# A change to a kernel

A Trainium2 kernel in raw Bass. Each change is traced through the code before it is run; then its result is given, and at the end why.

## The inputs

From the reference program:

~~~python
kernel_name = 'mk_sandwich_d2_jaxref_r8_a190e8'
~~~

The reference program's inputs, by name, type and shape:

~~~text
L0_attn_x: float32 [4, 1024, 128]
L0_attn_norm_w: float32 [128]
L0_attn_norm_b: float32 [128]
L0_attn_qkv_w: float32 [384, 128]
L0_attn_qkv_b: float32 [384]
L0_attn_proj_w: float32 [128, 128]
L0_attn_proj_b: float32 [128]
L0_ffn_w_up: float32 [512, 128]
L0_ffn_w_down: float32 [128, 512]
L1_attn_Wq: float32 [128, 128]
L1_attn_bq: float32 [128]
L1_attn_Wk: float32 [128, 128]
L1_attn_bk: float32 [128]
L1_attn_Wv: float32 [128, 128]
L1_attn_bv: float32 [128]
L1_attn_Wo: float32 [128, 128]
L1_attn_bo: float32 [128]
L1_ffn_Wg: float32 [128, 24]
L1_ffn_W1: float32 [24, 128, 512]
L1_ffn_b1: float32 [24, 512]
L1_ffn_W2: float32 [24, 512, 128]
L1_ffn_b2: float32 [24, 128]
L1_ffn_ln_hid_w: float32 [4, 512]
L1_ffn_ln_hid_b: float32 [4, 512]
L1_ffn_ln_out_w: float32 [128]
L1_ffn_ln_out_b: float32 [128]
~~~

## The kernel

This version passes the check below. Parts that the changes do not touch are left out, as marked.

~~~python
from contextlib import ExitStack
import numpy as np
import concourse.bass as bass
from concourse import mybir
F32 = mybir.dt.float32
BF16 = mybir.dt.bfloat16
I32 = mybir.dt.int32
ALU = mybir.AluOpType
ACT = mybir.ActivationFunctionType
AX = mybir.AxisListType
P = 128
B, L, D = 4, 1024, 128
T = B * L // P
TB = L // P
FF = 512
FC = FF // P
# ... lines 17 to 22 left out
class Chain:
    def __init__(self, engine, sem):
        self.engine, self.sem, self.n = engine, sem, 0
    def mark(self, op):
        op.then_inc(self.sem, 1)
        self.n += 1
        return op
    def wait(self):
        self.engine.wait_ge(self.sem, self.n)
# ... lines 32 to 56 left out
def first_attention(nc, R, A):
    with ExitStack() as ctx:
        sb = lambda n, s, d=F32: ctx.enter_context(nc.sbuf_tensor(n, s, d))
        pb = lambda n: ctx.enter_context(nc.psum_tensor(n, [P, 512], F32))
        used = []
        sem = lambda n: used.append(ctx.enter_context(nc.semaphore(n))) or used[-1]
# ... lines 63 to 83 left out
        up, dn, pk = sb("a_up", [P, FF]), sb("a_dn", [P, FF]), sb("a_pk", [P, FF])
# ... lines 85 to 90 left out
        x_in = [sem(f"x_in{b}") for b in range(B)]
        w_in = sem("w_in")
        ident_done, ones_done = sem("ident_done"), sem("ones_done")
        var_done, std_done, z_done = sem("var_done"), sem("std_done"), sem("z_done")
        folded, bias_mm = sem("folded"), sem("bias_mm")
        zt_mm, zt_done, g_mm, g_done = sem("zt_mm"), sem("zt_done"), sem("g_mm"), sem("g_done")
        r_mm, r_done, b_read = sem("r_mm"), sem("r_done"), sem("b_read")
        t1_mm, t1_done, s_mm, nm_done, exp_done, w_done = (sem(n) for n in (
            "t1_mm", "t1_done", "s_mm", "nm_done", "exp_done", "w_done"))
        m_mm, m_done, n_mm, n_done = sem("m_mm"), sem("m_done"), sem("n_mm"), sem("n_done")
        o_mm, o_read, abs_done, abs_mm = sem("o_mm"), sem("o_read"), sem("abs_done"), sem("abs_mm")
        r_ready, ln_done, nmr_done, y_done = sem("r_ready"), sem("ln_done"), sem("nmr_done"), sem("y_done")
        vs, ps = sem("a_vec"), sem("a_pool")
# ... lines 104 to 110 left out
        def _(act):
# ... lines 112 to 115 left out
            act.dma_start(up[:], A["w_up"]).then_inc(w_in, 16)
            act.dma_start(dn[:], A["w_down"]).then_inc(w_in, 16)
            for b in range(B):
# ... lines 119 to 121 left out
                nc.scalar.activation(r2[:, tb], v128[:, tb], ACT.Sqrt, bias=R["c_eps2"],
                                     scale=(1.0 + EPS) / D).then_inc(std_done, 1)
# ... lines 124 to 130 left out
            def std(b):
                tb = slice(b * TB, (b + 1) * TB)
                act.wait_ge(var_done, B + b + 1)
                nc.scalar.activation(r1[:, tb], v128[:, tb], ACT.Sqrt, bias=R["c_eps"],
                                     scale=1.0 / D).then_inc(std_done, 1)
            def normed(b):
                act.wait_ge(nmr_done, b + 1)
                for t in range(b * TB, (b + 1) * TB):
                    y = nc.scalar.activation(Y[:, t, :], Y[:, t, :], ACT.Identity, bias=nmr[:, t:t + 1],
                                             scale=r1[:, t:t + 1])
                y.then_inc(y_done, 1)
            std(0)
            for b in range(B):
                if b + 1 < B:
                    std(b + 1)
                if b < B - 1:
                    normed(b)
# ... lines 148 to 170 left out
        def _(v):
            c = Chain(v, vs)
            def fold_weights():
# ... lines 174 to 176 left out
                c.mark(nc.vector.tensor_reduce(ab[:, 0:1], up[:], AX.X, ALU.add, apply_absolute_value=True))
# ... lines 178 to 185 left out
            def thresholds():
                v.wait_ge(abs_mm, 1)
                c.mark(nc.vector.tensor_scalar(thr[:, 0:2], pM[:, 0:2], 0.5 / (D * FF), None, ALU.mult))
                c.mark(nc.vector.tensor_scalar(thr[:, 2:4], pM[:, 0:2], -0.5 / (D * FF), None, ALU.mult))
            def ternary():
                for w, out, k in ((up, R["up_t"], 0), (dn, R["down_t"], 1)):
# ... lines 192 to 199 left out
            def normed(b):
                tb = slice(b * TB, (b + 1) * TB)
                v.wait_ge(std_done, b + 1)
                c.mark(nc.vector.reciprocal(r2[:, tb], r2[:, tb]))
                nc.vector.reciprocal(r1[:, tb], r1[:, tb]).then_inc(r_ready, 1)
                c.wait()
                for t in range(b * TB, (b + 1) * TB):
                    z = nc.vector.tensor_scalar(Z[:, t, 0:D], X[:, t, :], mean[:, t:t + 1], r2[:, t:t + 1],
                                                ALU.subtract, ALU.mult)
                    if t % TB == TB - 1:
                        z.then_inc(z_done, 1)
# ... lines 211 to 232 left out
            def scales(b):
                tb = slice(b * TB, (b + 1) * TB)
                v.wait_ge(std_done, B + b + 1)
# ... lines 236 to 241 left out
            for b in range(B):
# ... lines 243 to 245 left out
                normed(b)
# ... lines 247 to 367 left out
def feed_forward(nc, R, A):
    with ExitStack() as ctx:
        sb = lambda n, s, d=F32: ctx.enter_context(nc.sbuf_tensor(n, s, d))
        pb = lambda n: ctx.enter_context(nc.psum_tensor(n, [P, 512], F32))
        used = []
        sem = lambda n: used.append(ctx.enter_context(nc.semaphore(n))) or used[-1]
# ... lines 374 to 376 left out
        H = sb("f_h", [P, 2, FC, CH])
        SQ = sb("f_sq", [P, 3, FC, CH])
        O = sb("f_o", [P, T, D])
# ... lines 380 to 386 left out
        var_done, std_done, z_done, zt_mm, zt_done = (sem(n) for n in (
            "var_done", "std_done", "z_done", "zt_mm", "zt_done"))
        up_mm, h_done, sq_done, down_mm, o_read = (sem(n) for n in (
            "up_mm", "h_done", "sq_done", "down_mm", "o_read"))
        s_done, rms_done, u_done = sem("s_done"), sem("rms_done"), sem("u_done")
        sqs_done, sum_mm, q_read, scale_done, u2_done = (sem(n) for n in (
            "sqs_done", "sum_mm", "q_read", "scale_done", "u2_done"))
        vs, ps = sem("f_vec"), sem("f_pool")
        block = ctx.enter_context(nc.Block())
        @block.scalar
        def _(act):
            def std(b):
# ... lines 399 to 401 left out
                nc.scalar.activation(r2[:, tb], v128[:, tb], ACT.Sqrt, scale=1.0 / D).then_inc(std_done, 1)
# ... lines 403 to 405 left out
            def deviations(part, ts):
                act.wait_ge(s_done, 2 * part + 1)
                nc.scalar.activation(q1[:, ts], ssq[:, ts], ACT.Sqrt, scale=1.0 / FF).then_inc(rms_done, 1)
# ... lines 409 to 414 left out
            for k in range(NCH):
# ... lines 416 to 419 left out
                if k >= 2:
                    act.wait_ge(down_mm, k - 1)
                    act.wait_ge(sq_done, FC * (k - 1))
                for f in range(FC):
                    act.wait_ge(up_mm, FC * k + f + 1)
                    nc.scalar.activation(H[:, k % 2, f, :], pU[f % 2][:], ACT.Gelu).then_inc(h_done, 1)
            act.wait_ge(scale_done, 1)
            for t in range(2 * TB):
                u = nc.scalar.activation(Z[:, t, :], O[:, t, :], ACT.Identity, bias=nmr[:, t:t + 1],
# ... lines 429 to 433 left out
        def _(pool):
            clear_semaphores(pool, R)
            for k in range(NCH):
                pool.wait_ge(sq_done, FC * (k + 1))
# ... lines 438 to 451 left out
        def _(v):
# ... lines 453 to 458 left out
            def normed(b):
                tb = slice(b * TB, (b + 1) * TB)
                v.wait_ge(std_done, b + 1)
                c.run(nc.vector.reciprocal(r1[:, tb], r1[:, tb]))
                c.run(nc.vector.tensor_tensor(r2[:, tb], r2[:, tb], r1[:, tb], ALU.mult))
                c.run(nc.vector.tensor_scalar(r2[:, tb], r2[:, tb], 1e-8, None, ALU.add))
                c.run(nc.vector.reciprocal(r2[:, tb], r2[:, tb]))
                c.run(nc.vector.tensor_tensor(r1[:, tb], r2[:, tb], r1[:, tb], ALU.mult))
                for t in range(b * TB, (b + 1) * TB):
                    z = nc.vector.tensor_scalar(Z[:, t, :], X[:, t, :], mean[:, t:t + 1], r1[:, t:t + 1],
                                                ALU.subtract, ALU.mult)
                    if t % TB == TB - 1:
                        z.then_inc(z_done, 1)
            def squares(k):
                for f in range(FC):
                    v.wait_ge(h_done, FC * k + f + 1)
                    if k >= 3 and f == 0:
                        v.wait_ge(sum_mm, k - 2)
                    nc.vector.tensor_tensor(SQ[:, k % 3, f, :], H[:, k % 2, f, :], H[:, k % 2, f, :],
                                            ALU.mult).then_inc(sq_done, 1)
            def outputs(k):
                ts = slice(4 * k, 4 * k + 4)
                v.wait_ge(down_mm, k + 1)
                nc.vector.tensor_copy(O[:, ts, :], pD[k % 2][:].rearrange("p (t d) -> p t d", t=4)).then_inc(o_read, 1)
# ... lines 483 to 485 left out
                for t in range(4 * k, 4 * k + 4):
                    c.mark(nc.vector.bn_stats(st[:, t, :], O[:, t, :]))
# ... lines 488 to 502 left out
            def output_normed(b):
                for t in range(b * TB, (b + 1) * TB):
                    u = nc.vector.tensor_scalar(Z[:, t, :], O[:, t, :], mean2[:, t:t + 1], q1[:, t:t + 1],
# ... lines 506 to 508 left out
            normed(0)
            for b in range(1, B):
                stats(b)
            for k in range(NCH):
                if k % 2 == 0 and k // 2 + 1 < B:
                    normed(k // 2 + 1)
# ... lines 515 to 527 left out
        def _(pe):
# ... lines 529 to 536 left out
            def up(k):
                pe.wait_ge(zt_done, k + 1)
                for f in range(FC):
                    n = FC * k + f
                    if n >= 2:
                        pe.wait_ge(h_done, n - 1)
                    mm(pU[f % 2][:], R["up_t"][:, f * P:(f + 1) * P], ZT[:, k * CH:(k + 1) * CH],
                       start=True, stop=True).then_inc(up_mm, 1)
            def down(k):
                pe.wait_ge(h_done, FC * (k + 1))
                if k >= 2:
                    pe.wait_ge(o_read, k - 1)
                for j in range(4):
                    for f in range(FC):
                        last = mm(pD[k % 2][:, j * P:(j + 1) * P], H[:, k % 2, f, j * P:(j + 1) * P],
                                  R["down_t"][:, f * P:(f + 1) * P], start=f == 0, stop=f == FC - 1)
# ... lines 553 to 562 left out
            for k in range(NCH):
                if k + 1 < NCH:
                    transposes(k + 1)
                up(k)
# ... lines 567 to 583 left out
def second_projections(nc, R, A, S):
    with ExitStack() as ctx:
        sb = lambda n, s, d=F32: ctx.enter_context(nc.sbuf_tensor(n, s, d))
        pb = lambda n: ctx.enter_context(nc.psum_tensor(n, [P, 512], F32))
        used = []
        sem = lambda n: used.append(ctx.enter_context(nc.semaphore(n))) or used[-1]
# ... lines 590 to 613 left out
        (w_in, var_done, std_done, z_done, zt_mm, zt_done, ab_mm, ab_read, q_done, hi_done, r_done, mid_done,
         lo_done, sq_done, n_mm, n_read, v_mm, v_read, m2_done, sh_done, m_done, pad_done, pad_out, pad_in, sh_out,
         ok_done, ok_mm) = (sem("b_" + n) for n in (
             "w_in", "var_done", "std_done", "z_done", "zt_mm", "zt_done", "ab_mm", "ab_read", "q_done", "hi_done",
             "r_done", "mid_done", "lo_done", "sq_done", "n_mm", "n_read", "v_mm", "v_read", "m2_done", "sh_done",
             "m_done", "pad_done", "pad_out", "pad_in", "sh_out", "ok_done", "ok_mm"))
        part_out = [sem(f"b_part_out{i}") for i in range(4)]
        vs = sem("b_vec")
# ... lines 622 to 672 left out
        def _(act):
            def std(b):
                tb = slice(b * TB, (b + 1) * TB)
                act.wait_ge(var_done, b + 1)
                nc.scalar.activation(r1[:, tb], v128[:, tb], ACT.Sqrt, bias=R["c_eps"],
                                     scale=1.0 / D).then_inc(std_done, 1)
# ... lines 679 to 693 left out
            for k in range(NCH):
# ... lines 695 to 698 left out
                for w in range(2):
# ... lines 700 to 708 left out
                    nc.scalar.square(sq[:, i % 2, :], q[:, i % 2, :]).then_inc(sq_done, 1)
# ... lines 710 to 718 left out
        def _(pool):
# ... lines 720 to 727 left out
            for i in range(2 * NCH):
                pool.wait_ge(ab_read, 2 * i + 2)
                if i >= 2:
                    pool.wait_ge(sq_done, i - 1)
# ... lines 732 to 738 left out
        def _(v):
# ... lines 740 to 745 left out
            def normed(b):
                tb = slice(b * TB, (b + 1) * TB)
                v.wait_ge(std_done, b + 1)
                c.run(nc.vector.reciprocal(r1[:, tb], r1[:, tb]))
                for t in range(b * TB, (b + 1) * TB):
                    z = nc.vector.tensor_scalar(Z[:, t, :], X[:, t, :], mean[:, t:t + 1], r1[:, t:t + 1],
                                                ALU.subtract, ALU.mult)
                    if t % TB == TB - 1:
                        z.then_inc(z_done, 1)
# ... lines 755 to 790 left out
            normed(0)
# ... lines 792 to 794 left out
            for i in range(2 * NCH):
# ... lines 796 to 803 left out
                if i % 4 == 1 and b < B:
                    normed(b)
# ... lines 806 to 817 left out
        def _(pe):
# ... lines 819 to 826 left out
            def norms(i):
# ... lines 828 to 830 left out
                pe.wait_ge(sq_done, i + 1)
# ... lines 832 to 860 left out
def exact_maxima(nc, R, S):
    with ExitStack() as ctx:
        sb = lambda n, s, d=F32: ctx.enter_context(nc.sbuf_tensor(n, s, d))
        sem = lambda n: ctx.enter_context(nc.semaphore(n))
# ... lines 865 to 870 left out
        qk_in, s_mm, max_done, t_mm, parts_done, shift_out, vs = (sem("m_" + n) for n in (
# ... lines 872 to 928 left out
                        last.then_inc(s_mm, 1)
                    pe.wait_ge(max_done, n * NS + NS)
                    for st in range(TB):
                        last = nc.tensor.transpose(pT[0:4, st * P:(st + 1) * P], mt[:, st, :], R["ident"][:])
                    last.then_inc(t_mm, 1)
HB = 2 * B
HU = NQ
G = HU * TB
NX = 4
TH = TB // 2
LATE = ((6, 0, 0), (8, 1, 0), (22, 2, 1), (25, 3, 1))
GR = 4
GT = T // GR
NE = 24
CAP = -(-2 * GT * P // NE)
ROWS = 96
EB = 4
# ... lines 946 to 959 stand in the diff
def place(stage, h, j):
    n = h * NT + j if stage in "xh" else h * 2 * GT + j
    return FIRST[f"{stage}{n // LENGTH[stage]}"] + n % LENGTH[stage]
def landed(engine, R, k):
    engine.wait_ge(R["landed"][k % FLIGHT], 16 * (k // FLIGHT + 1))
def gather(nc, R, k, dst, rows, idx, op=ALU.bypass):
    if k >= FLIGHT:
        landed(nc.gpsimd, R, k - FLIGHT)
    nc.gpsimd.indirect_dma_start(dst, None, rows, bass.IndirectOffsetOnAxis(ap=idx, axis=0),
                                 compute_op=op).then_inc(R["landed"][k % FLIGHT], 16)
def gather_x(nc, R, n):
    h, eb = n // NB, n % NB
    for j in range(TPB):
        gather(nc, R, place("x", h, TPB * eb + j), R["XS"][n % NXS][:, j, :],
               R["x_tokens"][h // 2].rearrange("t p d -> (t p) d"), R["IDX"][:, h, 0, TPB * eb + j:TPB * eb + j + 1])
class Room:
    def __init__(self, *parts):
# ... lines 977 to 1013 left out
class Choice:
    def __init__(self, nc, v, c, R, W, pair):
        self.nc, self.v, self.c, self.R, self.W, self.pair = nc, v, c, R, W, pair
# ... lines 1017 to 1082 left out
    def map_rows(self, h, bank):
        nc, R, MAP = self.nc, self.R, self.W.MAP
# ... lines 1085 to 1089 left out
        nc.vector.tensor_copy(R["IDX"][0:ROWS, h, :, :].rearrange("p q (e j) -> p q e j", j=TPB), MAP[:, 0:2, :, 0:TPB])
        nc.vector.tensor_copy(R["G128"][0:ROWS, h, :].rearrange("p (e j) -> p e j", j=TPB), MAP[:, 2, :, 0:TPB])
        nc.vector.tensor_copy(R["G96"][0:ROWS, h, :], MAP[:, 2, :, :].rearrange("p e r -> p (e r)"))
    def last_rows(self, h, bank):
        nc, R = self.nc, self.R
        extra = bank[ROWS:P, 0:TPB * 3 * NB].rearrange("p (j q e) -> p q e j", j=TPB, q=3)
        self.v.wait_ge(R["last_mm"], h + 1)
        nc.vector.tensor_copy(R["G128"][ROWS:P, h, :].rearrange("p (e j) -> p e j", j=TPB), extra[:, 2, :, :])
        nc.vector.tensor_copy(R["IDX"][ROWS:P, h, :, :].rearrange("p q (e j) -> p q e j", j=TPB),
# ... lines 1099 to 1114 left out
def last_products(nc, pe, R, W, bank, h):
    pe.wait_ge(R["map_read"], h + 1)
    for j in range(TPB):
# ... lines 1118 to 1120 left out
def late_products(nc, pe, R, OT, k, i, bank):
    if i % 2:
        pe.wait_ge(R["late_read"], k * NX + (i - NX))
    if i == 2:
        pe.wait_ge(R["yb_done"], k)
    for j in range(TH):
        if i % 2 == 0:
            last = nc.tensor.transpose(bank[:, j * P:(j + 1) * P], (R["O"], None, R["SO"])[i][:, j, :], R["ident"][:])
# ... lines 1129 to 1132 left out
    last.then_inc(R["late_mm"], 1)
class LateChain:
    def __init__(self, nc, v, c, R, OT, banks):
        self.nc, self.v, self.c, self.R, self.OT, self.banks = nc, v, c, R, OT, banks
        self.st, self.top, self.ix, self.low, self.LG = (R[n] for n in ("l_st", "l_top", "l_ix", "l_low", "l_lg"))
        self.mean, self.v128, self.r1, self.t1, self.t2 = R["l_small"]
    def read(self, p, i):
        nc, R = self.nc, self.R
        self.v.wait_ge(R["late_mm"], p * NX + (i + 1))
# ... lines 1142 to 1158 left out
    def output_statistics(self, p):
        self.v.wait_ge(self.R["late_read"], p * NX + 2)
# ... lines 1161 to 1173 left out
    def normed(self, p):
        for t in range(TH):
            y = self.nc.vector.tensor_scalar(self.R["SO"][:, t, :], self.R["X"][:, self.tiles(p).start + t, :],
                                             self.mean[:, t:t + 1], self.r1[:, t:t + 1], ALU.subtract, ALU.mult)
        y.then_inc(self.R["yb_done"], 1)
    def choices(self, p):
        nc, c, R = self.nc, self.c, self.R
        self.v.wait_ge(R["late_read"], (p + 1) * NX)
# ... lines 1182 to 1201 left out
def second_scores(nc, R, A, S):
    with ExitStack() as ctx:
        sb = lambda n, s, d=F32: ctx.enter_context(nc.sbuf_tensor(n, s, d))
        sem = lambda n: ctx.enter_context(nc.semaphore(n))
# ... lines 1206 to 1214 left out
        O, W1, W2 = R["O"], R["W1"], R["W2"]
        room = Room(W2[:, EARLY:NE].rearrange("p e c d -> p (e c d)"))
        W = Routes(room, 2)
        bf, bd = room.take(FF + D), room.take(FF + D)
# ... lines 1219 to 1222 left out
        qk_in = [sem(f"qk_in{i}") for i in range(2)]
        scores, exp_done, av_done, v_staged, acc_read, tr_mm, o_done, rec_done = (sem("s_" + n) for n in (
            "scores", "exp_done", "av_done", "v_staged", "acc_read", "tr_mm", "o_done", "rec_done"))
        v_zero, c_done, w_in, b_in, b_done, one_done, split_done = (sem("s_" + n) for n in (
            "v_zero", "c_done", "w_in", "b_in", "b_done", "one_done", "split_done"))
        vs = sem("s_vec")
        block = ctx.enter_context(nc.Block())
        UNROLLED = 5
        def over_halves(engine, half):
# ... lines 1232 to 1234 left out
            for k in range(UNROLLED, HB):
                half(k, False)
        @block.sync
        def _(sp):
# ... lines 1239 to 1245 left out
            for n in range(HB * NQ):
# ... lines 1247 to 1263 left out
        def _(act):
# ... lines 1265 to 1277 left out
            with act.Fori(UNROLLED, HB) as k:
                half(k, False)
        @block.gpsimd
        def _(pool):
# ... lines 1282 to 1316 left out
            for n in range(NXS):
                gather_x(nc, R, n)
                landed(pool, R, place("x", 0, TPB * n + TPB - 1))
        @block.vector
        def _(v):
            c = Chain(v, vs)
            chain = LateChain(nc, v, c, R, OT[:], [pX[0]] * NX)
# ... lines 1324 to 1330 left out
            def centre(w, total):
                n = w.shape[1]
                c.run(nc.vector.tensor_reduce(total, w, AX.X, ALU.add))
                return nc.vector.scalar_tensor_tensor(w, total.unsqueeze(2).broadcast_to([P, n, FF]), -1.0 / FF, w,
                                                      ALU.mult, ALU.add)
            def half(k):
# ... lines 1337 to 1342 left out
                for hu in range(HU):
                    v.wait_ge(av_done, k * G + TB * (hu + 1))
                    nc.vector.tensor_copy(AS[hu % 2][:], acc[hu % 2][:]).then_inc(acc_read, 1)
                    if k * NQ + hu + 2 < HB * NQ:
# ... lines 1347 to 1365 left out
                    nc.vector.tensor_tensor(O[:, :, col:col + 32].rearrange("p t (h e) -> p t h e", h=4),
                                            o[:, :, :, 0:HD], rec[:].unsqueeze(3).broadcast_to([P, 4, 4, HD]),
                                            ALU.mult).then_inc(o_done, 1)
                    if k and hu == 0:
# ... lines 1370 to 1372 left out
                        chain.normed(p)
# ... lines 1374 to 1394 left out
            centre(bf[:, 0:FF].unsqueeze(1), bsum).then_inc(b_done, 1)
            for k in range(HB):
# ... lines 1397 to 1400 left out
        def _(pe):
# ... lines 1402 to 1424 left out
            def transposes(k, first, hu):
                pe.wait_ge(acc_read, k * HU + (hu + 1))
                if hu >= 2 or not first:
                    pe.wait_ge(o_done, k * HU + (hu - 1))
                if hu % 2 == 0 and not first:
                    pe.wait_ge(R["late_read"], k * NX + (hu + 2 - NX))
# ... lines 1431 to 1434 left out
            def routes(k, g):
                bank = pX[1]
                for h, first_step in ((0, 7), (1, 23)):
                    if k == 5 and first_step <= g < first_step + GT:
                        if g == first_step:
                            pe.wait_ge(R["pf_done"], 1)
                            pe.wait_ge(o_done, k * HU + 2 * h)
                        position_products(nc, R, W, bank, h, g - first_step)
                for h, start, first_step in ((0, 6, 23), (1, 7, 7)):
                    if k == start and first_step <= g < first_step + GT:
                        if g == first_step:
                            pe.wait_ge(R["hot_done"], 2 * h + 2)
                            pe.wait_ge(o_done, k * HU + (2, 0)[h])
                        m = 2 * (g - first_step)
                        map_products(nc, R, W, bank, h, range(m, m + 2))
                if (k, g) == (7, 6):
                    pe.wait_ge(o_done, k * HU)
                    last_products(nc, pe, R, W, bank, 0)
                if (k, g) == (7, 23):
                    pe.wait_ge(o_done, k * HU + 2)
# ... lines 1455 to 1467 left out
            def half(k, first):
                unrolled = isinstance(k, int) and k >= UNROLLED
                for g in range(G):
# ... lines 1471 to 1478 left out
                    for step, i, halves in LATE:
                        if g == step and not first:
                            pe.wait_ge(o_done, k * HU + halves)
# ... lines 1482 to 1484 left out
            pe.wait_ge(w_in, 48)
            over_halves(pe, half)
            av(HB - 1, False, G - 2)
            av(HB - 1, False, G - 1)
            routes_read(HB - 1, HU - 1)
            transposes(HB - 1, False, HU - 1)
def token_rows(sp, R, p):
    t = p % B * TH
    sp.wait_ge(R["yb_done"], p + 1)
    sp.dma_start(R["x_tokens"][p // B][t:t + TH].rearrange("t p d -> p t d"), R["SO"][:]).then_inc(R["x_out"], 16)
def expert_layers(nc, R, A, DR):
    with ExitStack() as ctx:
        sb = lambda n, s, d=F32: ctx.enter_context(nc.sbuf_tensor(n, s, d))
        pb = lambda n: ctx.enter_context(nc.psum_tensor(n, [P, 512], F32))
        sem = lambda n: ctx.enter_context(nc.semaphore(n))
        X, ident, W1, W2 = R["X"], R["ident"], R["W1"], R["W2"]
        IDX, G128, G96, take, BS, I3, lnh = R["IDX"], R["G128"], R["G96"], R["take"], R["BS"], R["I3"], R["lnh"]
# ... lines 1502 to 1509 stand in the diff
        Yn = values.rearrange("p (t d) -> p t d", d=D)
        space = Room(values, YA[:].rearrange("p t k d -> p (t k d)"))
        OT = space.take(CH)
        W = Routes(space, 1)
        squares = R["SO"][:].rearrange("p t d -> p (t d)")
        free = R["EX"].rearrange("p h b r e -> p (h b r e)")[:, 0:2 * GT * (NE + 1)]
        lno = free[:, 0:2 * D].rearrange("p (k d) -> p k d", k=2)
        ssq, r1 = (free[:, 2 * D + NT * i:2 * D + NT * (i + 1)] for i in range(2))
        sto = free[:, 292:292 + 6 * GT].rearrange("p (t s) -> p t s", s=6)
        omean, ov, or1, ot1, ot2 = (free[:, 340 + GT * i:340 + GT * (i + 1)] for i in range(5))
        pX, pH, pN = pb("e_px"), [pb("e_ph0"), pb("e_ph1")], [pb("e_pn0"), pb("e_pn1")]
        pY = [pb("e_py0"), pb("e_py1")]
# ... lines 1522 to 1530 stand in the diff
        block = ctx.enter_context(nc.Block())
        NU = GR * NB
        def beside(m):
            h, j = m // NB, m % NB
            if h + 1 == GR or j == NB - 1:
                return range(0)
            n = (h + 1) * NB + j
            return range(n, n + (2 if j == NB - 2 else 1))
        @block.sync
        def _(sp):
            def h_store(n):
                for j in range(TPB):
                    m = n * TPB + j
                    sp.wait_ge(hs_done, m + 1)
                    sp.dma_start(DR["h"][n // NB][m % NT, :, :], HS[:, m % NT, :]).then_inc(h_out[n // NB], 16)
            def y_store(m):
                h, eb = m // NB, m % NB
                sp.wait_ge(ys_done, m + 1)
                sp.dma_start(DR["y"][h][eb * EB:(eb + 1) * EB, :, :].rearrange("e r d -> r e d"), YS[m % 2][:]
                             ).then_inc(ys_out[m % 2], 16)
            def x_store(h, half):
                sp.wait_ge(o_done, 2 * h + half + 1)
                for b in range(2 * half, 2 * half + 2):
                    t = b * TB + 2 * h
                    sp.dma_start(DR["out"][t * P:(t + 2) * P, :].rearrange("(t p) d -> p t d", p=P),
                                 X[:, t:t + 2, :]).then_inc(out_done, 16)
            sp.dma_start(lno, A["ln_out"].partition_broadcast(P)).then_inc(w_in, 16)
            for n in range(NB):
                h_store(n)
                if n == 3:
                    token_rows(sp, R, HB - 1)
            for m in range(NU):
                for n in beside(m):
# ... lines 1564 to 1567 left out
                if m == 3:
                    sp.wait_ge(R["rows_done"], GR)
                    sp.wait_ge(R["x_out"], 16 * HB)
# ... lines 1571 to 1573 left out
                            sp.dma_start(Yn[:, t:t + TH, :], R["x_tokens"][half][b * TH:(b + 1) * TH].rearrange("t p d -> p t d")
                                         ).then_inc(yn_in, 16)
            for h in (2, 3):
                x_store(h, 0)
                x_store(h, 1)
            sp.wait_ge(out_done, 16 * GR * B)
        @block.gpsimd
        def _(pool):
            token_numbers(nc, pool, R, W, 1)
            def inputs(first, end):
                for n in range(first, end):
                    if n % NB == 0 or n == first:
                        pool.wait_ge(R["rows_done"], n // NB + 1)
                    if n == 2 * NB:
                        pool.wait_ge(R["x_out"], 16 * HB)
                    pool.wait_ge(xt_mm, n - NXS + 1)
                    gather_x(nc, R, n)
            def partners(first, end):
# ... lines 1592 to 1599 stand in the diff
                if h >= 1:
                    pool.wait_ge(ya_read, 2 * h + half - 1)
                else:
                    pool.wait_ge(R["rows_done"], GR)
                for i in range(half * GT // 2, (half + 1) * GT // 2):
# ... lines 1605 to 1626 stand in the diff
            partners(17, 18)
            results(0, 1)
            results(1, 0)
            partners(18, 24)
            results(1, 1)
            for h in (2, 3):
                results(h, 0)
                results(h, 1)
        @block.tensor
        def _(pe):
            mm = nc.tensor.matmul
            def x_transposes(n):
                for j in range(TPB):
                    landed(pe, R, place("x", n // NB, n % NB * TPB + j))
                if n >= 1:
                    pe.wait_ge(xt_done, n)
# ... lines 1643 to 1649 stand in the diff
                for j in range(TPB):
                    m = n * TPB + j
                    if m >= 2:
                        pe.wait_ge(hs_done, m - 1)
                    experts = [n % NB * EB + (j if q < 3 else EB - 1) for q in range(4)]
                    for q, e in enumerate(experts):
                        mm(pH[m % 2][32 * q:32 * q + 32, :], XT[n % 2][:, j * P + 32 * q:j * P + 32 * q + 32],
                           W1[:, e, :], start=True, stop=False)
                    for q, e in enumerate(experts):
# ... lines 1659 to 1666 stand in the diff
                    pe.wait_ge(n_done, m + 1)
                if k >= 2:
                    pe.wait_ge(ht_done, k - 1)
                for j in range(TPB):
                    tr = nc.tensor.transpose(pN[k % 2][:, j * P:(j + 1) * P],
                                             HS[:, m % NB * TPB + j, c * P:(c + 1) * P], ident[:])
                tr.then_inc(hn_mm, 1)
            def down(m, c):
                eb, out = m % NB, pY[m % 2]
                if c == 0:
                    if m >= 2:
                        pe.wait_ge(ys_done, m - 1)
                    else:
                        pe.wait_ge(R["pos_read"], GR - 1 + m)
                    for e in range(EB):
                        mm(out[0:ROWS, e * D:(e + 1) * D], I3[:, eb * EB + e:eb * EB + e + 1].broadcast_to([P, ROWS]),
                           BS[:, FF:FF + D], start=e == 0, stop=False, skip_group_check=True)
                pe.wait_ge(ht_done, FC * m + c + 1)
                for e in range(EB):
                    last = mm(out[0:ROWS, e * D:(e + 1) * D], HT[(FC * m + c) % NHT][:, e * ROWS:(e + 1) * ROWS], W2[:, eb * EB + e, c, :],
                              start=False, stop=c == FC - 1, skip_group_check=True)
                last.then_inc(y_mm, 1)
            late = lambda i: late_products(nc, pe, R, OT, HB, i, pN[i % 2])
            late(0)
            x_transposes(0)
            for n in range(NB):
                up(n)
                if n in (0, 3, 4):
                    late({0: 1, 3: 2, 4: 3}[n])
            pe.wait_ge(R["pf_done"], 2)
            for h in (2, 3):
                for i in range(GT):
                    position_products(nc, R, W, pY[h - 2], h, i)
            pe.wait_ge(R["w2_in"], 32)
            for m in range(NU):
                h, j = m // NB, m % NB
                if j == 0:
                    for c in range(FC):
# ... lines 1705 to 1721 stand in the diff
                        pe.wait_ge(R["rows_done"], GR - 1)
                    map_products(nc, R, W, pM, m + 2, range(2 * GT))
                    last_products(nc, pe, R, W, pM, m + 2)
        @block.scalar
        def _(act):
            def xt(n):
                act.wait_ge(xt_mm, n + 1)
                if n >= 2:
                    act.wait_ge(h_mm, TPB * (n - 1))
                nc.scalar.copy(XT[n % 2][:], pX[:, 0:TPB * P]).then_inc(xt_done, 1)
            def hidden(n):
                if n % NB < NB - 1:
                    xt(n + 1)
                for j in range(TPB):
                    m = n * TPB + j
                    act.wait_ge(h_mm, m + 1)
                    if n >= NB and j == 0:
                        act.wait_ge(hn_mm, FC * (n - NB + 1))
                    nc.scalar.activation(HS[:, m % NT, :], pH[m % 2][:], ACT.Copy,
# ... lines 1741 to 1747 stand in the diff
                                         accum_out=ssq[:, t % NT:t % NT + 1]).then_inc(sq_done, 1)
                act.wait_ge(sq_done, TPB * (m + 1))
# ... lines 1750 to 1758 stand in the diff
                        act.wait_ge(y_mm, k - NHT + 1)
                    src = pN[k % 2][:, 0:TPB * P].rearrange("p (j s) -> p j s", j=TPB)
                    for cols, slots in ((slice(0, TPB * ROWS), slice(0, ROWS)), (slice(TPB * ROWS, EB * ROWS), slice(ROWS, P))):
                        r = nc.scalar.activation(HT[k % NHT][:, cols].rearrange("p (j s) -> p j s", j=TPB), src[:, :, slots],
                                                 ACT.Relu, bias=lnh[:, 1, h, c:c + 1], scale=lnh[:, 0, h, c:c + 1])
                    r.then_inc(ht_done, 1)
            xt(0)
            for n in range(NB):
                hidden(n)
            exponents(nc, act, R, 1)
            act.wait_ge(R["late_mm"], HB * NX - 1)
            act.wait_ge(R["x_out"], 16 * HB)
            for h in range(GR):
                m = h * NB
                std(m)
                std(m + 1)
                relu(m)
                if h + 1 < GR:
                    xt(m + NB)
                for j in range(NB - 2):
                    if j < 2:
                        std(m + j + 2)
                    relu(m + j + 1)
                    if 1 <= j <= 2:
# ... lines 1783 to 1792 stand in the diff
                    act.wait_ge(ov_done, 2 * half + n + 1)
                    nc.scalar.activation(or1[:, ts], ov[:, ts], ACT.Sqrt, bias=eps, scale=1.0 / D).then_inc(od_done, 1)
        @block.vector
        def _(v):
            c = Chain(v, vs)
# ... lines 1798 to 1803 stand in the diff
                c.run(nc.vector.reciprocal(r1[:, ts], r1[:, ts]))
                for t in range(ts.start, ts.stop):
                    y = nc.vector.tensor_scalar(HS[:, t, :], HS[:, t, :], r1[:, t:t + 1], None, ALU.mult)
                y.then_inc(n_done, 1)
            def result(m):
                h, eb = m // NB, m % NB
                v.wait_ge(y_mm, FC * (m + 1))
                if m >= 2:
                    v.wait_ge(ys_out[m % 2], 16 * (m // 2))
                nc.vector.tensor_tensor(YS[m % 2][:], pY[m % 2][0:ROWS, :].rearrange("p (e d) -> p e d", e=EB),
                                        G96[0:ROWS, h, eb * EB:(eb + 1) * EB].unsqueeze(2).broadcast_to([ROWS, EB, D]),
                                        ALU.mult).then_inc(ys_done, 1)
            def normalise(h, half, eps):
                tiles = range(half * GT // 2, (half + 1) * GT // 2)
                ts = slice(tiles.start, tiles.stop)
                for i in tiles:
                    c.mark(nc.vector.bn_stats(sto[:, i, :], Yn[:, i // 2 * TB + 2 * h + i % 2, :]))
                c.wait()
                last = finish_stats(nc, c, sto[:, ts, :], omean[:, ts], ov[:, ts], ot1[:, ts], ot2[:, ts], D)
                if h < GR - 1:
                    c.run(last)
                    rsqrt(nc, c, ov[:, ts], or1[:, ts], ot1[:, ts], 1.0 / D, eps)
                else:
                    last.then_inc(ov_done, 1)
                    v.wait_ge(od_done, 2 * half + (1 if eps == LN_EPS else 2))
# ... lines 1829 to 1833 left out
            def output(h, half):
# ... lines 1835 to 1837 left out
                for j in range(GT * half, GT * half + GT):
                    landed(v, R, place("y", h, j))
                c.run(nc.vector.tensor_tensor(y, y, ya[:, :, :, 0, :], ALU.add))
                nc.vector.tensor_tensor(y, y, ya[:, :, :, 1, :], ALU.add).then_inc(ya_read, 1)
                v.wait_ge(ya_read, 2 * h + half + 1)
                normalise(h, half, LN_EPS)
                for k, op in ((0, ALU.mult), (1, ALU.add)):
                    for b in range(2 * half, 2 * half + 2):
                        y = Yn[:, b * TB + 2 * h:b * TB + 2 * h + 2, :]
                        c.mark(nc.vector.tensor_tensor(y, y, lno[:, k:k + 1, :].broadcast_to([P, 2, D]), op))
                    c.wait()
                normalise(h, half, EPS)
                x = group(X[:], h)[:, bs, :, :].rearrange("p b r d -> p b (r d)")
                nc.vector.tensor_tensor(x, x, group(Yn, h)[:, bs, :, :].rearrange("p b r d -> p b (r d)"), ALU.add
                                        ).then_inc(o_done, 1)
            p = HB - 1
            chain.read(p, 0)
            chain.read(p, 1)
            chain.output_statistics(p)
            chain.inverse_deviation()
            chain.output_normed()
            chain.residual(p)
            chain.inverse_deviation()
            chain.normed(p)
# ... lines 1862 to 1881 stand in the diff
            normed(4)
            normed(5)
            for j in range(2, NB):
                result(j)
            v.wait_ge(w_in, 16)
# ... lines 1887 to 1897 stand in the diff
                    output(1, 0)
                for j in range(2, NB):
                    result(m + j)
                    if h == 2 and j in (2, 4):
                        output(0, j // 2 - 1)
                    if h == 3 and j in (2, 4):
                        output(j // 2, 2 - j // 2)
            output(2, 1)
            output(3, 0)
            output(3, 1)
SIGNALS = ("late_mm", "late_read", "yb_done", "x_out", "ex_ready", "ex_done", "pf_done", "pos_mm", "pos_read", "iota_done",
           "tok_done", "hot_done", "map_mm", "map_read", "last_mm", "rows_done", "ln_in", "w2_in")
def build(nc, A, out):
    with ExitStack() as ctx:
        sb = lambda n, s, d=F32: ctx.enter_context(nc.sbuf_tensor(n, s, d))
        consts = sb("consts", [P, 8])
        R = {
# ... lines 1915 to 1917 left out
        with nc.sbuf_tensor("up_t", [P, FF], F32) as R["up_t"], nc.sbuf_tensor("down_t", [P, FF], F32) as R["down_t"]:
# ... lines 1919 to 1929 left out
        R["landed"] = [ctx.enter_context(nc.semaphore(f"landed{i}")) for i in range(FLIGHT)]
        R["W1"], R["W2"] = sb("w_1", [P, NE, FF]), sb("w_2", [P, NE, FC, D])
        R["x_tokens"] = [nc.dram_tensor(f"x_tokens{i}", (T // 2, P, D), F32, kind="Internal").ap() for i in range(2)]
        R["EX"] = sb("gate_exponents", [P, GR, B, 2, NE + 1])[:]
        R["eidx"], R["quarter"] = (sb(n, [P, GR, B, 2, 2])[:] for n in ("experts_chosen", "quarter"))
        R["iota"] = sb("iota", [P, NE])[:]
        R["onesb"], R["before"] = (R["ones"][:, i * P // 2:(i + 1) * P // 2].bitcast(BF16) for i in range(2))
        R["IDX"], R["G128"], R["G96"] = sb("rows_of", [P, GR, 2, NT], I32), sb("gate_of", [P, GR, NT]), sb("gate_96", [P, GR, NE])
        R["take"], R["lnh"] = sb("take", [P, T, 2], I32), sb("ln_hid", [P, 2, GR, FC])
        R["XS"] = [sb(f"x_in{i}", [P, TPB, D]) for i in range(NXS)]
        R["BS"], R["I3"] = sb("bias_split", [P, FF + D], BF16), sb("expert_hot", [P, NE], BF16)
        R["O"], R["SO"] = sb("l_o", [P, TH, D]), sb("l_so", [P, TH, D])
# ... lines 1942 to 1946 left out
        DR = {"out": out,
              "h": [nc.dram_tensor(f"h_rows{h}", (NT, P, FF), F32, kind="Internal").ap() for h in range(GR)],
              "y": [nc.dram_tensor(f"y_rows{h}", (NE, ROWS, D), F32, kind="Internal").ap() for h in range(GR)]}
        second_scores(nc, R, A, S)
        expert_layers(nc, R, A, DR)
def layout(inputs):
    a = {k: np.asarray(v) for k, v in inputs.items()}
    f = lambda z: np.ascontiguousarray(z, dtype=np.float32)
    w, bq = a["L0_attn_qkv_w"], a["L0_attn_qkv_b"]
    got = {
# ... lines 1957 to 1963 left out
        "w_down": f(a["L0_ffn_w_down"].T.reshape(FC, P, D).transpose(1, 0, 2).reshape(P, FF)),
# ... lines 1965 to 1986 left out
    got["b12"] = np.zeros((P, FF + D), np.float32)
# ... lines 1988 to 1990 left out
    got["ln_hid"] = f(ln.reshape(2, GR, FC, P).transpose(3, 0, 1, 2))
    got["ln_out"] = f(np.stack([a["L1_ffn_ln_out_w"], a["L1_ffn_ln_out_b"]]))
    return got
def kernel(**inputs):
# ... lines 1995 to 1997 left out
    arrays = layout(inputs)
# ... lines 1999 to 2004 left out
~~~

## The check

Each version is built for the chip and then run in the instruction-level simulator with its race detector on. The run must end, and the outputs must be finite and agree with the reference within bounds. A version can fail by a data race, a semaphore race, a deadlock, NaN or inf, wrong values, a read of memory that it has not written, or a refusal by the build. The simulator fills memory that was never written with NaN and refuses most reads of bytes that still belong to an earlier tile. The race detector takes semaphore waits and drains, with what follows from them, as order. Queue order serves between TensorE's matmuls and transposes, except in the row-tile case below; on another engine it does not order a compute instruction's write after an earlier compute instruction's read, whatever the distance. It also counts as data races, when nothing orders them, two engines on one PSUM bank and 32-partition quadrant, reads included; two matmuls from different row tiles of one tiling mode into one bank and quadrant; and two Pool instructions in which different Q7 cores both read or both write the same 16 partitions, the cores being counted from each operand's start partition. A wait on an engine's compute instruction covers its earlier compute instructions. Most reads of SBUF or PSUM bytes last written under another tensor's name are refused, padding included.

## Change 1, to the kernel above

~~~diff
--- before.py
+++ after.py
@@ -946,14 +946,15 @@
 NB = NE // EB
 TPB = 3
 NT = NB * TPB
-NXS = 4
+NXS = 3
 FLIGHT = 4
 EARLY = 6
-NHT = 6
-STAGES = ("x0 x1 x2 x3 x4 x5 x6 x7 x8 x9 "
-          "h0 h1 h2 h3 x10 h4 x11 h5 x12 x13 x14 x15 "
-          "h6 h7 h8 h9 x16 h10 x17 h11 x18 x19 y0 x20 x21 "
-          "h12 h13 h14 h15 x22 h16 x23 h17 y1 y2 "
+NHT = 4
+NGA = 3
+STAGES = ("x0 x1 x2 x3 x4 x5 x6 x7 x8 "
+          "h0 h1 h2 x9 h3 x10 h4 x11 h5 x12 x13 x14 "
+          "h6 h7 h8 x15 h9 x16 h10 x17 h11 x18 x19 y0 x20 "
+          "h12 h13 h14 x21 h15 x22 h16 x23 h17 y1 y2 "
           "h18 h19 h20 h21 h22 h23 y3 y4 y5 y6 y7").split()
 LENGTH = {"x": TPB, "h": TPB, "y": GT}
 FIRST = {s: sum(LENGTH[q[0]] for q in STAGES[:i]) for i, s in enumerate(STAGES)}
@@ -1502,8 +1503,8 @@
         XS = R["XS"]
         XT = [sb(f"e_xt{i}", [P, TPB * P]) for i in range(2)]
         HS = sb("e_hs", [P, NT, FF])
-        HT = [sb(f"e_ht{c}", [P, TPB * P])[:] for c in range(NHT - 1)]
-        HT.append(R["O"][:].rearrange("p t d -> p (t d)")[:, 0:TPB * P])
+        HT = [sb(f"e_ht{c}", [P, TPB * P])[:] for c in range(NHT)]
+        GA = [R["O"][:].rearrange("p t d -> p (t d)"), sb("e_ga1", [P, FF])[:], sb("e_ga2", [P, FF])[:]]
         YS = [sb(f"e_ys{i}", [ROWS, EB, D]) for i in range(2)]
         YA = sb("e_ya", [P, GT, 2, D])
         values = R["V"][:].rearrange("p n t e -> p (n t e)")
@@ -1522,9 +1523,9 @@
         pM = pb("e_pm")
         w_in, yn_in = sem("e_w_in"), sem("e_yn_in")
         (xt_mm, xt_done, h_mm, hs_done, n_done, hn_mm, ht_done, y_mm, ys_done, ya_read, o_done,
-         sq_done, std_done, ov_done, od_done, out_done) = (sem("e_" + n) for n in (
+         sq_done, std_done, ov_done, od_done, out_done, add_done) = (sem("e_" + n) for n in (
              "xt_mm", "xt_done", "h_mm", "hs_done", "n_done", "hn_mm", "ht_done", "y_mm", "ys_done",
-             "ya_read", "o_done", "sq_done", "std_done", "ov_done", "od_done", "out_done"))
+             "ya_read", "o_done", "sq_done", "std_done", "ov_done", "od_done", "out_done", "add_done"))
         h_out = [sem(f"e_h_out{h}") for h in range(GR)]
         ys_out = [sem(f"e_ys_out{i}") for i in range(2)]
         vs = sem("e_vec")
@@ -1592,8 +1593,13 @@
                 h = first // NB
                 pool.wait_ge(h_out[h], 16 * NT)
                 for j in range(first % NB * TPB, (end - h * NB) * TPB):
-                    gather(nc, R, place("h", h, j), HS[:, j, :], DR["h"][h].rearrange("t p f -> (t p) f"),
-                           IDX[:, h, 1, j:j + 1], ALU.add)
+                    t = h * NT + j
+                    if t < NGA:
+                        pool.wait_ge(R["late_mm"], HB * NX + 1)
+                    else:
+                        pool.wait_ge(add_done, t - NGA + 1)
+                    gather(nc, R, place("h", h, j), GA[t % NGA], DR["h"][h].rearrange("t p f -> (t p) f"),
+                           IDX[:, h, 1, j:j + 1])
             def results(h, half):
                 for i in range(2):
                     pool.wait_ge(ys_out[i], (h + 1) * NB // 2 * 16)
@@ -1605,22 +1611,28 @@
                     for k in range(2):
                         gather(nc, R, place("y", h, 2 * i + k), YA[:, i, k, :], DR["y"][h].rearrange("e r d -> (e r) d"),
                                take[:, h * GT + i, k:k + 1])
-            inputs(4, 10)
-            partners(0, 4)
+            inputs(3, 9)
+            partners(0, 3)
+            inputs(9, 10)
+            partners(3, 4)
             inputs(10, 11)
             partners(4, 5)
             inputs(11, 12)
             partners(5, 6)
-            inputs(12, 16)
-            partners(6, 10)
+            inputs(12, 15)
+            partners(6, 9)
+            inputs(15, 16)
+            partners(9, 10)
             inputs(16, 17)
             partners(10, 11)
             inputs(17, 18)
             partners(11, 12)
             inputs(18, 20)
             results(0, 0)
-            inputs(20, 22)
-            partners(12, 16)
+            inputs(20, 21)
+            partners(12, 15)
+            inputs(21, 22)
+            partners(15, 16)
             inputs(22, 23)
             partners(16, 17)
             inputs(23, 24)
@@ -1643,7 +1655,7 @@
                 for j in range(TPB):
                     tr = nc.tensor.transpose(pX[:, j * P:(j + 1) * P], XS[n % NXS][:, j, :], ident[:])
                 tr.then_inc(xt_mm, 1)
-            def up(n, then=()):
+            def up(n):
                 if n % NB < NB - 1:
                     x_transposes(n + 1)
                 pe.wait_ge(xt_done, n + 1)
@@ -1659,8 +1671,6 @@
                         last = mm(pH[m % 2][32 * q:32 * q + 32, :], I3[:, e:e + 1].broadcast_to([P, 32]),
                                   BS[:, 0:FF], start=False, stop=True)
                     last.then_inc(h_mm, 1)
-                    for k in then[j:j + 1]:
-                        h_transposes(k // FC, k % FC)
             def h_transposes(m, c):
                 k = FC * m + c
                 if c == 0:
@@ -1705,17 +1715,12 @@
                         h_transposes(m, c)
                     if h + 1 < GR:
                         x_transposes(m + NB)
-                if j == NB - 2 and h + 1 < GR:
-                    h_transposes(m + 1, 0)
-                    h_transposes(m + 1, 1)
-                    up(m + NB, (FC * (m + 1) + 2, FC * (m + 1) + 3))
-                    up(m + NB + 1)
                 for c in range(FC):
                     down(m, c)
-                    if j < NB - 2 or j == NB - 2 and h + 1 == GR:
+                    if j < NB - 1:
                         h_transposes(m + 1, c)
-                if j < NB - 2 and h + 1 < GR:
-                    up(m + NB)
+                for n in beside(m):
+                    up(n)
                 if m < 2:
                     pe.wait_ge(R["hot_done"], 2 * (m + 3))
                     if m:
@@ -1741,7 +1746,7 @@
                                          scale=G128[:, n // NB, m % NT:m % NT + 1]).then_inc(hs_done, 1)
             def std(m):
                 for t in range(m * TPB, (m + 1) * TPB):
-                    landed(act, R, place("h", t // NT, t % NT))
+                    act.wait_ge(add_done, t + 1)
                     if t >= 1:
                         act.wait_ge(sq_done, t)
                     nc.scalar.activation(squares, HS[:, t % NT, :], ACT.Square,
@@ -1750,9 +1755,9 @@
                 ts = slice(m % NB * TPB, (m % NB + 1) * TPB)
                 nc.scalar.activation(r1[:, ts], ssq[:, ts], ACT.Sqrt, bias=R["c_ln_eps"],
                                      scale=1.0 / FF).then_inc(std_done, 1)
-            def relu(m, chunks=range(FC)):
+            def relu(m):
                 h = m // NB
-                for c in chunks:
+                for c in range(FC):
                     k = FC * m + c
                     act.wait_ge(hn_mm, k + 1)
                     if k >= NHT:
@@ -1783,10 +1788,9 @@
                         std(m + j + 3)
                     for n in beside(m + j):
                         hidden(n)
-                relu(m + NB - 1, range(0, 2))
+                relu(m + NB - 1)
                 for n in beside(m + NB - 2):
                     hidden(n)
-                relu(m + NB - 1, range(2, FC))
             for half in range(2):
                 ts = slice(half * GT // 2, (half + 1) * GT // 2)
                 for n, eps in enumerate((R["c_ln_eps"], R["c_eps"])):
@@ -1798,6 +1802,10 @@
             chain = LateChain(nc, v, c, R, OT, [pN[i % 2] for i in range(NX)])
             choice = Choice(nc, v, c, R, W, 1)
             group = lambda ap, h: ap.rearrange("p (b h r) d -> p b h r d", b=B, h=GR)[:, :, h, :, :]
+            def added(m):
+                for t in range(m * TPB, (m + 1) * TPB):
+                    landed(v, R, place("h", t // NT, t % NT))
+                    nc.vector.tensor_tensor(HS[:, t % NT, :], HS[:, t % NT, :], GA[t % NGA], ALU.add).then_inc(add_done, 1)
             def normed(m):
                 ts = slice(m % NB * TPB, (m % NB + 1) * TPB)
                 v.wait_ge(std_done, m + 1)
@@ -1862,20 +1870,26 @@
             chain.read(p, 2)
             chain.read(p, 3)
             chain.choices(p)
+            added(0)
             choice.prefixes()
+            added(1)
             normed(0)
             choice.positions(2, pY[0])
             choice.positions(3, pY[1])
             choice.gates()
+            added(2)
             normed(1)
             choice.values()
+            added(3)
             normed(2)
             choice.spread(2)
             result(0)
             choice.map_rows(2, pM)
             choice.last_rows(2, pM)
+            added(4)
             choice.spread(3)
             normed(3)
+            added(5)
             result(1)
             choice.map_rows(3, pM)
             choice.last_rows(3, pM)
@@ -1887,11 +1901,18 @@
             v.wait_ge(yn_in, 16 * HB)
             for h in range(1, GR):
                 m = h * NB
-                for j in range(3):
-                    normed(m + j)
+                added(m)
+                added(m + 1)
+                normed(m)
+                added(m + 2)
+                normed(m + 1)
+                added(m + 3)
+                normed(m + 2)
                 result(m)
+                added(m + 4)
                 normed(m + 3)
                 result(m + 1)
+                added(m + 5)
                 normed(m + 4)
                 normed(m + 5)
                 if h == 3:
~~~

### Trace

1. The hunks in order:
   - NXS 4 to 3, NHT 6 to 4, NGA = 3, new STAGES order.
   - HT becomes four own buffers. GA is R["O"] plus two [P, FF] buffers.
   - New semaphore `add_done`.
   - `partners` gathers into GA with no accumulate and waits `late_mm` or `add_done`.
   - The Pool call order is recut.
   - PE: `up` loses `then`, the special j == NB-2 branch goes, and `up` follows `down` through `beside(m)`.
   - ACT: `std` waits `add_done`, `relu` is no longer split.
   - DVE: `added(m)` is placed among the other calls.

2. Does the Pool order equal STAGES?
   - The earlier block gathers x0 to x2 (`range(NXS)`). Then come x3–x8, h0–h2, x9, h3, x10, h4, x11, h5, x12–x14, h6–h8, x15, h9, x16, h10, x17, h11, x18, x19, y0, x20, h12–h14, x21, h15, x22, h16, x23, h17, y1, y2, h18–h23, y3, y4–y7.
   - STAGES reads the same, name by name, so `place` names the right gather. Each gather k waits for k-4, so a landed count stands for one gather.

3. XS with three slots: `pool.wait_ge(xt_mm, n - NXS + 1)`. For n = 3 this is 1, for n = 8 it is 6, for n = 23 it is 21. In each case the transposes of block n-3 are done, which are the slot's last reads.

4. HT with four slots: relu k waits `y_mm >= k - NHT + 1`. For k = 4 that is 1, so `down(0,0)` has read slot 0. PE issues `down(m,c)` before `h_transposes(m+1,c)`, so relu(1) c = 0..3 needs y_mm 1..4, each available. The last, k = 95, needs 92 = down(22,3), issued before `h_transposes(23,3)`. No cycle there.

5. Is GA[0] = R["O"] free at the first gather? It is [P, 4*128] = 512 columns, equal to FF.
   - The gather for t = 0 waits `late_mm >= HB*NX+1`, the completion of late(0), which is the printed reader of O. It also waits h_out[0] = 288.
   - The later h_stores sit on sync behind `token_rows(sp, R, HB - 1)`, which waits yb_done, so chain.normed is past too. Late product 3 precedes up(5) on PE, hence also the full h_out[0].
   - Whether left-out lines of `choices` touch O does not show.

6. GA reuse: t = 3 waits add_done 1, t = 71 waits 69, each the add of t-3. The add reads GA after `landed`. All 128 rows are written by the gather before the add, so no NaN is read.

7. HS accesses:
   - The add follows `landed`, which follows h_out of the whole group. So the ACT write (via hs_done) and the store's DMA read are ordered before it.
   - ACT's Square waits `add_done >= t+1`. `normed` waits std_done, which covers both the add and the Square read. The VectorE page of the Trainium skill warns that a same-engine read-after-write is unsafe without a semaphore; here the path through ACT supplies one.
   - The next group's hidden(n) waits `hn_mm >= FC*(n-NB+1)`, after DVE's write and PE's reads.

8. Operand legality: the add takes two fp32 SBUF inputs, both starting at partition 0, so the quadrant hang does not apply. The gather is the form already used for x.

9. Deadlock, first group. `added(0)` needs h0, hence hidden(0..5) and x8 (xt_mm 6, from up(4)). Those need only late reads and yb_done, both earlier on DVE.
   - h1 needs adds 1–3. h2 needs adds 4–6, after `prefixes`.
   - x9 needs xt_mm 7, the x_transposes(6) at m = 0 after h_transposes(0). That needs normed(0), which stands before `added(3)`. std(0) and std(1) need `added(0)` and `added(1)`, both issued by then.
   - `added(4)` needs x10, xt_mm 8, from up(6), which precedes the map products for route 2. `added(5)` needs x11, xt_mm 9: x_transposes(8) at the head of up(7). That is reached after h_transposes(2), which needs normed(2) and relu(2); ACT issues relu(2) before std(4). No back edge.

10. Could ACT stall between std(4) and hidden(7)? std(4) takes `added(4)`, which DVE issues before spread(3). up(7) wants hs_done 22 for m = 23, from hidden(7) itself. std(5) takes `added(5)`, whose needs ended at the head of up(7). ACT proceeds.

11. The removed branch: at m = 4 PE now does down(4), h_transposes(5), up(10), up(11). ACT does relu(5) and then hidden(10), hidden(11). relu(5) needs y_mm 17..20 from down(4), already issued, and hidden(10) needs hn_mm 20. The sequences agree, and no wait was lost with the branch.

12. Middle group, h = 1.
   - x14 needs xt_mm 12 (up(10)). h6 takes adds 16..18, h7 19..21, h8 22..24. std(7) precedes relu(6) on ACT, and `added(7)` precedes normed(6).
   - x15 needs xt_mm 13, x_transposes(12) at m = 6 after normed(6); `added(9)` comes later. x16 comes from up(12), x17 from the head of up(13), matching step 9.
   - result(6) needs ys_out[0] of 48, from y_store(0), (2), (4), whose results are already issued.

13. Last group: h18–h23 interleave with added(18..23), needing adds 52 and up. y1 and y2 precede them: y2 wants ya_read 1 from output(0,0), done in h = 2. y3 wants ya_read 2, from output(0,1), also in h = 2. output(1,0) follows normed(23) and reads y2. No loop.

14. Space, in bytes per partition: GA +4096, HT -1536, XS -1536, net +1024.
   - HS 36864, XT 3072, HT 6144, GA 4096, YS 4096, YA 8192: 62464.
   - W1 and W2 98304, XS 4608, O and SO 4096, EX 3200: 172672.
   - Experts, quarter, iota, rows, gates, take, ln, bias and hot come to 3568: 176240.
   - X of 32*128*4 = 16384, and V as 32 tiles again 16384 (Yn is grouped into 32): 209008.
   - The SBUF page of the Trainium skill gives about 208 KiB, leaving about 3,800 for identity, ones and small tiles. Identity and ones take about 1024 if they are [P, 128] fp32. The remaining declarations are left out, so the sum does not close, though the small tiles need not exceed it.

15. Forecast: no ordering fault was found, and the arithmetic is unchanged apart from the add moving to DVE. The riskiest new access is the gather into GA[0], memory of R["O"], closed by `pool.wait_ge(R["late_mm"], HB * NX + 1)`; its reuse is closed by the add_done wait. The remaining risk is space, left open by unprinted declarations. A pass is expected.

Verdict before the run: it passes the check (chance of passing: 77 in 100).

### Result

The version deadlocked.

~~~text
DeadlockException: Deadlock detected!
simulate(): machine quiescent with 54 timeline(s) still parked — deadlock:
  core 0 I-10833: parked on SemWait { wait: SyncWait { sync_type: semaphore, id: 137, ant_name: Some("e_add_done"), wait_mode: sem_ge_imm, wait_value: Some(1), wait_reg: None }, receive_overhead_ns: 8 }
  core 0 I-11781: parked on SemWait { wait: SyncWait { sync_type: semaphore, id: 220, ant_name: Some("landed3"), wait_mode: sem_ge_imm, wait_value: Some(112), wait_reg: None }, receive_overhead_ns: 7 }
[cut]
~~~

## Trying a fix

Timeline I-10833 waits for `e_add_done` 1, which is `std(0)` on ACT. I-11781 waits for `landed3` 112: since 112 = 16 * (27 // 4 + 1) and 27 % 4 = 3, it is `added(0)` waiting for gather 27, the first of h0 after the 27 gathers of x0 to x8. The message is cut before Pool. Change 1 makes Pool wait for `late_mm` 8 * 4 + 1 = 33 before that gather. But `late(0)` serves p = HB - 1: `read(p, 0)` expects 7 * 4 + 1 = 29, and `late(3)` ends the count at 32. So 33 never comes. A repair can take a reachable count past the reads of `R["O"]`. 29 covers `late(0)`; 31, which ACT already uses, also covers `late(2)` and through its `yb_done` wait the DVE work up to `chain.normed(p)`. No other printed wait has the slip.

~~~diff
--- before.py
+++ after.py
@@ -1596,5 +1596,5 @@
                     t = h * NT + j
                     if t < NGA:
-                        pool.wait_ge(R["late_mm"], HB * NX + 1)
+                        pool.wait_ge(R["late_mm"], HB * NX - 1)
                     else:
                         pool.wait_ge(add_done, t - NGA + 1)
~~~

`late(2)` is issued after `up(3)`, before the last two of the blocks that fill `h_out[0]`, so count 31 arrives without any help from the adds and gather 27 can start. The later chain of adds, input gathers and `normed` calls, recounted for all four groups, shows no cycle. Space is unchanged and the build already passed. What remains is a use of `R["O"]` in left-out lines of `choices`, or a fault the deadlock hid; both look unlikely. Chance of passing: 88 in 100.

The patched version passed the check.

The run confirms that 31 is reached and that the later order of gathers, adds and transposes closes; the patched version was not run on a chip. The patch cures the fault. It asks for two more late products than the read of `R["O"]` needs, but gives up no overlap: `pool.wait_ge(h_out[h], 16 * NT)` just before already implies `up(5)`, which PE issues after `late(3)`. The change's gathers and adds all stay.

## Why change 1 failed

A wait for at least a count can pass only if the increments made since the semaphore last stood at zero reach it; the four late products in `expert_layers` close the count of the last half, not a new one. Before the change the part of `R["O"]` used by `HT` was first written by `relu`, behind ACT's `act.wait_ge(R["late_mm"], HB * NX - 1)`, which is reached. A chip would hang as well: the Trainium skill's page on debugging hangs lists unsatisfiable semaphore waits as a cause (not run).

The trace in hindsight. Step 5 went wrong. It says the gather waits "`late_mm >= HB*NX+1`, the completion of late(0)" and checks only which read needed protection, not whether the value is reached. The value treats the argument `HB` of `late_products` as the count's base.

The printed code showed the offset: `read` waits `p * NX + (i + 1)` with `p = HB - 1`, and `late_products` itself waits on `late_read` for `k * NX + (i - NX)`, one half less than k.

Step 9 then found no deadlock in the first group without counting this wait, and step 15 named the same line as the one that closes the riskiest access. The slot, gather-order and `add_done` counts of steps 2 to 4, 6 and 11 to 13 hold when recounted, and the patched version passed with them unchanged.

To carry over. When a change adds a wait on a counter raised in an earlier phase, total its increments since it last stood at zero, leaving out the trips that skip the increment, and compare with existing waits on that counter before accepting what the value is meant to stand for.
